# Two transformer layers with attention, expert routing and mixture-of-experts feed-forward

A Trainium2 kernel in raw Bass, and a series of changes to it. Each change is traced through the code, then its result is given.

The kernel runs two layers over 8 batches of 256 tokens with width 256, as a chain of blocks in which each engine has its own instruction stream and counted semaphores order the engines. `project_block` forms the projections, `attend_block` the attention, and `route_block` picks two experts per token and writes row numbers to `m["slot"]` and `m["slot_back"]`. The Pool queue then scatters token rows by indirect DMA into a DRAM buffer sorted by expert, the expert blocks compute on that buffer, and indirect gathers bring the results back into `back`. The scatters, and the gathers in `experts1_block`, alternate between two semaphores, and each waits until all earlier transfers on its own semaphore have landed. The gathers in `project_block` have one semaphore per batch, and `rows_here` is raised when a batch is complete.

## The inputs

The reference program's inputs, by name, type and shape:

~~~text
x: float32 [8, 256, 256]
ctx_1024: float32 [8, 256, 256]
mask_BxSxS2_bf0: bool [8, 256, 256]
L0_xattn_Wq: float32 [256, 256]
L0_xattn_Wk: float32 [256, 256]
L0_xattn_Wv: float32 [256, 256]
L0_xattn_Wout: float32 [256, 256]
L0_xattn_b_out: float32 [256]
L0_ffn_Wg: float32 [256, 16]
L0_ffn_bg: float32 [16]
L0_ffn_bias: float32 [16]
L0_ffn_W1: float32 [16, 256, 512]
L0_ffn_b1: float32 [16, 512]
L0_ffn_W2: float32 [16, 512, 256]
L0_ffn_b2: float32 [16, 256]
L1_xattn_Wq: float32 [256, 256]
L1_xattn_bq: float32 [256]
L1_xattn_Wk: float32 [256, 256]
L1_xattn_bk: float32 [256]
L1_xattn_Wv: float32 [256, 256]
L1_xattn_bv: float32 [256]
L1_xattn_Wo: float32 [256, 256]
L1_xattn_bo: float32 [256]
L1_ffn_ln_g: float32 [256]
L1_ffn_ln_b: float32 [256]
L1_ffn_Wr: float32 [256, 7]
L1_ffn_W1: float32 [7, 256, 1024]
L1_ffn_W3: float32 [7, 256, 1024]
L1_ffn_W2: float32 [7, 1024, 256]
L1_ffn_W1s: float32 [256, 1024]
L1_ffn_W3s: float32 [256, 1024]
L1_ffn_W2s: float32 [1024, 256]
~~~

## The kernel

This version passes the check below. Parts that the changes do not touch are left out, as marked.

~~~python
from contextlib import ExitStack, contextmanager
import numpy as np
import concourse.bass as bass
from concourse import mybir
F32 = mybir.dt.float32
F32R = mybir.dt.float32r
BF16 = mybir.dt.bfloat16
I32 = mybir.dt.int32
U32 = mybir.dt.uint32
U8 = mybir.dt.uint8
ALU = mybir.AluOpType
ACT = mybir.ActivationFunctionType
AX = mybir.AxisListType
P = 128
B, S, D = 8, 256, 256
T = B * S
NT = T // P
TPB = S // P
DC = D // P
H = 16
DK = D // H
HPC = P // DK
LN_EPS = 1e-5
PARTS = 3
STACK_Q = (0, 0, 0, 1, 1, 2)
STACK_K = (0, 1, 2, 0, 1, 0)
KS = len(STACK_Q) * DK
G = 4
KT = KS + 2 * G
NG = H // G
ROWS = P // G
MASKED = -1e30
FLOOR = -1e25
E0, F0 = 16, 512
FC0 = F0 // P
W0 = DC * F0 + FC0 * D
NB0 = 2 * T // P + E0
# ... lines 38 to 41 left out
XT = -(-CAP // P)
ROWS1 = E1 * CAP + XT * P
LAST = CAP - (XT - 1) * P
HALF = XT // 2 * P
OUT_OF_RANGE = 1e6
@contextmanager
def signals(nc, resting):
    mine = []
    def signal(name):
        mine.append(nc.alloc_semaphore(name=name))
        return mine[-1]
    yield signal
    nc.clear_and_free_semaphores(mine)
    again = [nc.alloc_semaphore(name=s.name + "_rest", num=s.num) for s in mine]
    while resting:
        nc.release_semaphore(resting.pop())
    resting += again
def alloc(nc, ctx):
    def sb(name, shape, dt=F32):
        return ctx.enter_context(nc.sbuf_tensor(name, shape, dt))
# ... lines 62 to 71 left out
    m["slot"] = sb("slot", [P, 2, NT], U32)
    m["slot_back"] = sb("slot_back", [P, 2, NT], U32)
    m["block_expert"] = sb("block_expert", [P, NB0], I32)
    return m
# ... lines 76 to 78 left out
        def _(pool):
            pool.memset(m["ident"][:], 0.0)
            pool.memset(m["ones"][:], 1.0)
            pool.memset(m["before"][:], 1.0)
            pool.memset(m["minus"][:], 0.0)
            pool.drain()
            pool.affine_select(out=m["ident"][:], in_=m["ident"][:], compare_op=ALU.not_equal, fill=1.0,
                               base=0, pattern=[[-1, P]], channel_multiplier=1)
            pool.affine_select(out=m["before"][:], in_=m["before"][:], compare_op=ALU.is_gt, fill=0.0,
                               base=0, pattern=[[1, P]], channel_multiplier=-1)
            for part in range(2):
                pool.drain()
                pool.affine_select(out=m["minus"][:], in_=m["minus"][:], compare_op=ALU.not_equal, fill=-1.0,
                                   base=-(KS + part * G), pattern=[[-1, G], [0, S]], channel_multiplier=1)
            pool.drain()
            pool.tensor_copy(m["identb"][:], m["ident"][:])
# ... lines 95 to 102 left out
def primed(eng, *signals):
    for s in signals:
        eng.sem_inc(s, 1)
def done(n):
    return n + 2
def before(n):
    return n + 1
def project_block(nc, m, layer, W, parts_dram, q_from=None, kv_from=None, vals=None, stacks=None, scatter=None, masks=None):
# ... lines 111 to 114 left out
    with ctx:
        def sb(name, shape, dt=F32):
            return ctx.enter_context(nc.sbuf_tensor(f"{name}_{tag}", shape, dt))
        signal = ctx.enter_context(signals(nc, m["resting"]))
        def sem(name):
            return signal(f"{name}_{tag}")
        def sems(name):
            return [sem(f"{name}{j}") for j in range(2)]
        def sems2(name):
# ... lines 124 to 139 left out
        ps = ctx.enter_context(nc.psum_tensor(f"proj_ps_{tag}", [P, 8, 512], F32))
        KB, VB, TB, QB = 0, 2, 4, 6
        w_loaded = sem("w_loaded")
        x_loaded, back_loaded, rows_here = sems("x_loaded"), [sem(f"back_loaded{n}") for n in range(B)], sem("rows_here")
        var_ready, root_ready = sem("var_ready"), sem("root_ready")
        ctx_loaded = sems("ctx_loaded")
        h_ready, turned, hT_ready = sems("h_ready"), sems("turned"), sems("hT_ready")
        k_made, v_made, q_made = sems("k_made"), sems("v_made"), sems("q_made")
        k_taken, v_taken, q_taken = sems("k_taken"), sems("v_taken"), sems("q_taken")
        high_ready, parts_ready, parts_stored = sems2("high_ready"), sems2("parts_ready"), sems2("parts_stored")
        parts_free = sems("parts_free")
        if masks:
            flags = sb("flags", [P, 2, B, TPB, S], U8)
            later = sb("later", [P, 2, TPB, S], BF16)
        slots_filled, stack_loaded, flags_loaded = sems("slots_filled"), sem("stack_loaded"), sem("flags_loaded")
        block = ctx.enter_context(nc.Block())
        matrices = ([(wk, "Wk"), (wv, "Wv")] if 1 in kinds else []) + ([(wq, "Wq")] if 0 in kinds else [])
        weights = 16 * (len(matrices) + (3 if biased else 0))
        def next_one(i, j):
            return (i, 1) if j == 0 else (i + 1, 0)
        @block.sync
        def _(sp):
            def load_ctx(i, j):
                src = kv_from.rearrange("(c p) t -> p c t", p=P)
                at = src[:, :, bass.ds((2 * i + j) * S, S)]
                sp.wait_ge(v_made[j], before(i))
                sp.dma_start(cst[:, j, :, :], at).then_inc(ctx_loaded[j], 16)
# ... lines 167 to 171 left out
            for q, (dst, name) in enumerate(matrices):
                sp.dma_start(dst[:], W[name].rearrange("(c p) n -> p c n", p=P)).then_inc(w_loaded, 16)
                if x is not None and q == 0:
                    load_x(0)
            if biased:
# ... lines 177 to 182 left out
            def pair(i, more):
                for j in range(2):
                    if more and 1 in kinds:
                        load_ctx(i + 1, j)
                    for w in kinds:
# ... lines 188 to 197 left out
            with sp.Fori(0, B // 2 - 1) as i:
                pair(i, True)
            pair(B // 2 - 1, False)
        @block.gpsimd
        def _(pool):
            if masks:
# ... lines 204 to 206 left out
                for w in range(2):
                    pool.dma_start(flags[:, w], masks[w].rearrange("b (t p) k -> p b t k", p=P)).then_inc(flags_loaded, 16)
                pool.memset(later[:], 0.0)
                pool.drain()
                for t in range(TPB):
                    pool.affine_select(out=later[:, 0, t], in_=later[:, 0, t], compare_op=ALU.is_ge, fill=MASKED,
                                       base=t * P, pattern=[[-1, S]], channel_multiplier=1)
                    pool.affine_select(out=later[:, 1, t], in_=later[:, 1, t], compare_op=ALU.is_ge, fill=MASKED,
                                       base=-t * P, pattern=[[1, S]], channel_multiplier=-1)
                pool.wait_ge(flags_loaded, 32)
                for n in range(B):
                    pool.tensor_scalar(shut[:, :, n], flags[:, :, n], MASKED, None, ALU.mult)
                pool.drain()
                for n in range(B):
                    pool.tensor_tensor(shut[:, :, n], shut[:, :, n], later[:], ALU.add)
            if scatter:
                rows, to = scatter
                for c in range(2):
                    for t in range(NT):
                        if c * NT + t >= 2:
                            pool.wait_ge(slots_filled[t % 2], 16 * ((c * NT + t) // 2))
                        pool.indirect_dma_start(to, bass.IndirectOffsetOnAxis(ap=m["slot"][:, c, t:t + 1], axis=0),
                                                rows[:, t, :], None, bounds_check=to.shape[0] - 1,
                                                oob_is_err=False).then_inc(slots_filled[t % 2], 16)
                for filled in slots_filled:
                    pool.wait_ge(filled, 16 * NT)
            if ye is not None:
                for n in range(B):
                    for t in range(TPB):
                        for c in range(2):
                            at = m["slot_back"][:, c, n * TPB + t:n * TPB + t + 1]
                            pool.indirect_dma_start(back[:, n, t, c], None, ye, bass.IndirectOffsetOnAxis(ap=at, axis=0)).then_inc(back_loaded[n], 16)
                    if n:
                        pool.wait_ge(back_loaded[n - 1], 16 * 2 * TPB)
                        pool.sem_inc(rows_here, 1)
                pool.wait_ge(back_loaded[B - 1], 16 * 2 * TPB)
                pool.sem_inc(rows_here, 1)
        @block.vector
        def _(dve):
            primed(dve, *h_ready)
            if biased:
                primed(dve, *v_taken)
# ... lines 249 to 292 left out
            def pair(i, more):
                for j in range(2):
# ... lines 295 to 299 left out
                    if 1 in kinds:
                        split(i, j, 1)
                    if biased and 1 in kinds:
                        dve.wait_ge(v_made[j], done(i))
                        out = vals[:, bass.ds((2 * i + j) * TPB, TPB), :, :]
# ... lines 305 to 314 left out
            with dve.Fori(0, B // 2 - 1) as i:
                pair(i, True)
            pair(B // 2 - 1, False)
        @block.scalar
        def _(act):
# ... lines 320 to 363 left out
            if stacks:
                for w in kinds:
                    act.wait_ge(parts_stored[0][w], 16 * DC)
                load_stack(act, stacks, 0, parts_dram, 0, stack_loaded)
            pair(B // 2 - 1, False)
            if stacks:
                act.wait_ge(stack_loaded, 16 * 2 * len(STACK_Q))
        @block.tensor
        def _(pe):
# ... lines 373 to 410 left out
            with pe.Fori(0, B // 2 - 1) as i:
                pair(i, True)
            pair(B // 2 - 1, False)
def load_stack(eng, stacks, j, parts_dram, n, loaded):
    for w in range(2):
        for r, part in enumerate((STACK_Q, STACK_K)[w]):
            src = parts_dram[w, part].rearrange("(h d) t -> d h t", d=DK)[:, :, bass.ds(n * S, S)]
            eng.dma_start(stacks[w][r * DK:(r + 1) * DK, j], src).then_inc(loaded, 16)
def lead(eng, signal, n):
    eng.sem_inc(signal, n)
def free(u):
    return u + 1
def ready(u, n=0):
    return u + 1 + n
def attend_block(nc, m, layer, W, shut, parts_dram, stacks, vals, fill):
    causal = shut is not None
    ctx = ExitStack()
    with ctx:
        def sb(name, shape, dt=F32):
            return ctx.enter_context(nc.sbuf_tensor(f"{name}_{layer}", shape, dt))
        signal = ctx.enter_context(signals(nc, m["resting"]))
        def sem(name):
            return signal(f"{name}_{layer}")
        def sems(name, n=2):
            return [sem(f"{name}{j}") for j in range(n)]
        RING = 2
# ... lines 437 to 451 left out
        ps = ctx.enter_context(nc.psum_tensor(f"att_ps_{layer}", [P, 8, 512], F32))
        SB, TB, OB, MB, XB = 0, 2, 4, 6, 7
        wo_loaded = sem("wo_loaded")
        bo_loaded, bo_joined, zeros_stored = sem("bo_loaded"), sem("bo_joined"), sem("zeros_stored")
        stacks_loaded = sems("stacks_loaded")
        v_ready = sem("v_ready")
        scored, reduced = sem("scored"), sem("reduced")
# ... lines 459 to 464 left out
        AHEAD = 2 * H
        UNITS = [(0, 0, 4), (1, 0, 2), (1, 2, 2)] if causal else [(t, x, 2) for t in range(TPB) for x in (0, 2)]
        NU = len(UNITS)
        WIDE = S + P if causal else 2 * S
# ... lines 469 to 482 left out
        def batches(eng, batch):
            batch(0, 0, 0, True, False)
            with eng.Fori(0, B // 2 - 1) as i:
                batch(2 * i + 1, 1, i, False, False)
                batch(2 * i + 2, 0, i + 1, False, False)
            batch(B - 1, 1, B // 2 - 1, False, True)
        def by_query(at):
            return ps[:, OB + at[3] % 2, S:2 * S].rearrange("p (t x r) -> p t x r", t=TPB, x=G)
        @block.sync
        def _(sp):
            load_stack(sp, stacks, 1, parts_dram, 1, stacks_loaded[1])
            sp.dma_start(bo[:], W["bo"].partition_broadcast(P)).then_inc(bo_loaded, 16)
            sp.dma_start(wo[:], W["Wo"].rearrange("(c p) n -> p c n", p=P)).then_inc(wo_loaded, 16)
            with sp.Fori(0, B // 2 - 1) as i:
                for j in range(2):
                    n = 2 * i + 2 + j
                    sp.wait_ge(scoredT, (n + 1) * H)
                    load_stack(sp, stacks, j, parts_dram, n, stacks_loaded[j])
        @block.gpsimd
        def _(pool):
            pool.memset(v[:], 1.0)
            pool.drain()
            def values(n, j):
                for t in range(TPB):
                    last = pool.tensor_copy(v[:, j, t, :, 0:DK], vals[:, bass.ds(n * TPB + t, 1), :, :].rearrange("p a h d -> p (a h) d"))
                last.then_inc(v_ready, 1)
            values(0, 0)
            values(1, 1)
            if fill:
                pool.memset(zeros[:], 0.0)
            pool.drain()
            pool.wait_ge(bo_loaded, 16)
            pool.tensor_tensor(m["xres"][:], m["xres"][:], bo[:].unsqueeze(1).to_broadcast([P, NT, D]), ALU.add).then_inc(bo_joined, 1)
            zero_parts = [buf.rearrange("r d -> (r d)").rearrange("(p f) -> p f", p=P) for buf in fill]
            def clear_rows(n):
                for part in zero_parts:
                    cols = part.shape[1] // B
                    pool.dma_start(part[:, bass.ds(n * cols, cols)], zeros[:, 0:cols]).then_inc(zeros_stored, 16)
            clear_rows(0)
            clear_rows(1)
            with pool.Fori(0, B // 2 - 1) as i:
                for j in range(2):
                    n = 2 * i + 2 + j
                    pool.wait_ge(valued, (n - 1) * NG + 2)
                    values(n, j)
                    clear_rows(n)
            if fill:
                pool.wait_ge(zeros_stored, 16 * len(fill) * B)
        @block.vector
        def _(dve):
# ... lines 533 to 577 left out
            def batch(n, j, r, first, last):
                for g in range(NG):
                    at = (n, j, r, g)
                    more, started = not (last and g == NG - 1), not (first and g == 0)
                    if more:
                        for u in range(NU):
                            reduce(after(at), u)
                            if u == 0 and g == 3 and not first:
                                residual(n - 1)
                        tops(after(at))
                    elif g == 3:
                        residual(n - 1)
                    if started:
                        normalize(prior(at))
                    if g == 3 and not first:
                        statistics(n - 1)
                        aggregate(n - 1)
# ... lines 595 to 605 left out
        def _(act):
            lead(act, exped, RING)
            def take(at):
                g = at[3]
                act.wait_ge(valued, ready(group(at), 2))
                act.wait_ge(normed, free(group(at)))
                act.activation(o[:, g % 2], ps[:, OB + g % 2, 0:S], ACT.Copy).then_inc(o_ready, 1)
            def take_all(n):
                act.wait_ge(all_turned, n + 1)
                act.activation(oT[:].rearrange("p c s -> p (c s)"), ps[:, XB, :], ACT.Copy).then_inc(all_taken, 1)
            def batch(n, j, r, first, last):
                for g in range(NG):
                    at = (n, j, r, g)
                    act.wait_ge(top_turned, ready(group(at)))
                    act.activation(qs[KS:KT, j, g * G:(g + 1) * G, :], ps[KS:KT, MB, 0:S].unsqueeze(1).to_broadcast([2 * G, G, S]),
                                   ACT.Copy).then_inc(row_ready, 1)
                    if not (first and g == 0):
                        take(prior(at))
                    act.wait_ge(valued, free(group(at)))
                    for x in range(G):
                        act.wait_ge(scoredT, ready(n * H + g * G + x, AHEAD))
                        act.activation(probs[:, g % 2, x, 0:WIDE], ps[:, TB + x % RING, 0:WIDE], ACT.Exp, scale=DK ** -0.5).then_inc(exped, 1)
                    if g == 1 and not first:
                        take_all(n - 1)
            batches(act, batch)
            take((B - 1, 1, None, NG - 1))
            take_all(B - 1)
        @block.tensor
        def _(pe):
            lead(pe, valued, 2)
            lead(pe, scoredT, AHEAD)
            def score(at, u):
                n, j, r, g = at
                qt, x0, heads = UNITS[u]
                if g == 0 and u == 0:
                    if not (isinstance(n, int) and n == 0):
                        pe.wait_ge(stacks_loaded[j], 16 * len(STACK_Q) * 2 * (r + j))
# ... lines 643 to 742 left out
def route_block(nc, m, layer, E, a, hall):
    ctx = ExitStack()
    with ctx:
        def sb(name, shape, dt=F32):
            return ctx.enter_context(nc.sbuf_tensor(f"{name}_r{layer}", shape, dt))
        signal = ctx.enter_context(signals(nc, m["resting"]))
        def sem(name):
            return signal(f"{name}_r{layer}")
        def sems(name, n=2):
            return [sem(f"{name}{j}") for j in range(n)]
        capped = layer == 1
# ... lines 754 to 786 left out
        ps = ctx.enter_context(nc.psum_tensor(f"route_ps_{layer}", [P, 8, 512], F32))
        TB, LB, RB, CB = 0, 2, 3, 4
        w_loaded, const_ready = sem("w_loaded"), sem("const_ready")
        var_ready, root_ready = sem("var_ready"), sem("root_ready")
        h_ready, turned, hT_ready = sems("h_ready"), sems("turned"), sems("hT_ready")
        logits_made = sems("logits_made")
        kept_copy = sems("kept_copy")
        gap_ready, gap_exp = sem("gap_ready"), sem("gap_exp")
        sums_ready, ranks_made = sem("sums_ready"), sem("ranks_made")
# ... lines 796 to 798 left out
        def _(sp):
            sp.dma_start(wr[:], a["Wr" if capped else "Wg"].rearrange("(c p) e -> p c e", p=P)).then_inc(w_loaded, 16)
            for x, name in enumerate(("ln_g", "ln_b") if capped else ("bg", "bias")):
                dst = lng if capped else bias
                sp.dma_start(dst[:, x, :], a[name].partition_broadcast(P)).then_inc(w_loaded, 16)
        @block.gpsimd
        def _(pool):
            def small(out, pattern, base=0, channel=0):
                return pool.iota(out, pattern=pattern, base=base, channel_multiplier=channel,
                                 allow_small_or_imprecise_dtypes=True)
            primed(pool, *kept_copy)
            small(fall[:], [[-1, E]], base=E)
            small(rise[:], [[1, E]])
            small(steps[:], [[P, NT]])
            small(blocks[:], [[1, NB0]])
            small(upto[:], [[-1, E], [1, E]])
            pool.drain()
            pool.tensor_scalar(upto[:], upto[:], 0.0, None, ALU.is_le).then_inc(const_ready, 1)
            with pool.Fori(0, B // 2) as i:
                for j in range(2):
                    pool.wait_ge(h_ready[j], done(i))
                    pool.tensor_copy(hall[:, bass.ds((2 * i + j) * TPB, TPB), :], hs[:, j]).then_inc(kept_copy[j], 1)
        @block.scalar
        def _(act):
            primed(act, *hT_ready)
            rstd_steps_scalar(act, m, var_ready, root_ready)
            with act.Fori(0, B // 2) as i:
                for j in range(2):
                    act.wait_ge(turned[j], done(i))
                    act.wait_ge(logits_made[j], before(i))
                    act.activation(hT[:, j].rearrange("p c s -> p (c s)"), ps[:, TB + j, :], ACT.Copy).then_inc(hT_ready[j], 1)
            act.wait_ge(gap_ready, 1)
            act.activation(e2[:], e2[:], ACT.Exp).then_inc(gap_exp, 1)
        @block.tensor
        def _(pe):
# ... lines 834 to 855 left out
            with pe.Fori(0, B // 2 - 1) as i:
                pair(i, True)
            pair(B // 2 - 1, False)
            pe.wait_ge(sums_ready, 1)
            picks = pick[:].rearrange("p c t e -> p (c t e)")
            incl = sums[:, 0].rearrange("p n e -> p (n e)")
            pe.matmul(ps[:, RB, 0:N2 * E], m["before"][:], picks, start=True, stop=False, skip_group_check=True)
            pe.matmul(ps[:, RB, E:N2 * E], m["ones"][:], incl[:, 0:(N2 - 1) * E], start=False, stop=True, skip_group_check=True)
            pe.matmul(ps[:, CB, 0:E], m["ones"][:], incl[:, (N2 - 1) * E:N2 * E], start=True, stop=True).then_inc(ranks_made, 1)
        @block.vector
        def _(dve):
# ... lines 867 to 896 left out
            def then(ins):
                dve.drain()
            def over_tiles(ap):
                return ap.unsqueeze(1).to_broadcast([P, NT, E])
            src = logits
            for c in range(2):
# ... lines 903 to 928 left out
            picks = pick[:].rearrange("p c t e -> p (c t) e")
            def over_all(ap):
                return ap.unsqueeze(1).to_broadcast([P, N2, E])
            if capped:
                then(dve.tensor_tensor(work[:], ranks, picks, ALU.mult))
# ... lines 934 to 940 left out
                then(dve.tensor_tensor(home[:], slotf[:], kept[:], ALU.mult))
                dve.tensor_copy(m["slot_back"][:].rearrange("p c t -> p (c t)"), home[:])
                then(dve.tensor_scalar(kept[:], kept[:], -OUT_OF_RANGE, OUT_OF_RANGE, ALU.mult, ALU.add))
                then(dve.tensor_tensor(slotf[:], slotf[:], kept[:], ALU.add))
                dve.tensor_copy(m["slot"][:].rearrange("p c t -> p (c t)"), slotf[:])
            else:
# ... lines 947 to 955 left out
                then(dve.tensor_reduce(pos[:], work[:], AX.X, ALU.add))
                dve.tensor_copy(m["slot_back"][:].rearrange("p c t -> p (c t)"), pos[:])
                dve.tensor_copy(m["slot"][:].rearrange("p c t -> p (c t)"), pos[:])
                then(dve.tensor_tensor(past[:], last_blk[:].unsqueeze(1).to_broadcast([P, NB0, E]), blocks[:].unsqueeze(2).to_broadcast([P, NB0, E]), ALU.is_le))
# ... lines 960 to 962 left out
def experts0_block(nc, m, a, xe, ye):
    ctx = ExitStack()
    with ctx:
        def sb(name, shape, dt=F32):
            return ctx.enter_context(nc.sbuf_tensor(f"{name}_e0", shape, dt))
        signal = ctx.enter_context(signals(nc, m["resting"]))
        def sem(name):
            return signal(f"{name}_e0")
        def sems(name, n):
            return [sem(f"{name}{j}") for j in range(n)]
        RING = 4
# ... lines 974 to 980 left out
        ps = ctx.enter_context(nc.psum_tensor("e0_ps", [P, 8, 512], F32))
        XB, HB, YB = 0, 2, 4
        b_loaded = sem("b_loaded")
        w_loaded, x_loaded, y_stored = sems("w_loaded", RING), sems("x_loaded", RING), sems("y_stored", RING)
        turned, xT_ready, hid_made, hid_ready = sem("turned"), sem("xT_ready"), sem("hid_made"), sem("hid_ready")
        y_made, y_ready, y_free = sem("y_made"), sem("y_ready"), sem("y_free")
        block = ctx.enter_context(nc.Block())
        TURNED, MADE, Y_MADE = RING, 2, RING
# ... lines 989 to 995 left out
        def _(sp):
            sp.dma_start(b1[:], a["b1"]).then_inc(b_loaded, 16)
            sp.dma_start(b2[:].rearrange("p e d -> p (e d)"), a["b2"].rearrange("e d -> (e d)").partition_broadcast(P)).then_inc(b_loaded, 16)
            with sp.Fori(0, NB0 // RING) as i:
                for j in range(RING):
                    n = RING * i + j
                    e = sp.value_load(m["block_expert"][0:1, bass.ds(n, 1)], min_val=0, max_val=E0 - 1)
                    sp.wait_ge(turned, free(n))
                    sp.dma_start(x[:, j], xe[bass.ds(n * P, P), :]).then_inc(x_loaded[j], 16)
                    sp.wait_ge(y_made, free(n))
                    sp.dma_start(w[:, j], a["W_0"][bass.ds(e, 1)].rearrange("a p f -> p (a f)")).then_inc(w_loaded[j], 16)
        @block.gpsimd
        def _(pool):
            lead(pool, y_free, RING)
            def store(i, j):
                n = RING * i + j
                pool.wait_ge(y_ready, ready(n, 2))
                pool.dma_start(ye[bass.ds(n * P, P), :], y[:, j]).then_inc(y_stored[j], 16)
            def landed(i, j):
                pool.wait_ge(y_stored[j], 16 * (i + 1))
                pool.sem_inc(y_free, 1)
            store(0, 0)
            store(0, 1)
            with pool.Fori(0, NB0 // RING - 1) as i:
                for j in range(RING):
                    store(*at(i, j + 2))
                    landed(i, j)
            last = NB0 // RING - 1
            for j in range(RING):
                if j + 2 < RING:
                    store(last, j + 2)
                landed(last, j)
        @block.scalar
        def _(act):
            lead(act, hid_ready, 2)
            act.wait_ge(b_loaded, 32)
            with act.Fori(0, NB0 // RING) as i:
                for j in range(RING):
                    n = RING * i + j
                    e = act.value_load(m["block_expert"][0:1, bass.ds(n, 1)], min_val=0, max_val=E0 - 1)
                    act.wait_ge(hid_made, ready(n, MADE))
                    act.wait_ge(y_made, free(n) + Y_MADE - 2)
                    for f in range(FC0):
                        last = act.activation(hid[:, j % 2, f, :], ps[:, HB + j % 2, f * P:(f + 1) * P], ACT.Relu,
                                              bias=b1[:, bass.ds(e, 1), f])
                    last.then_inc(hid_ready, 1)
        @block.vector
        def _(dve):
            lead(dve, y_ready, 2)
            lead(dve, xT_ready, 2)
            dve.wait_ge(b_loaded, 32)
            def take_rows(i, j):
                n = RING * i + j
                dve.wait_ge(turned, ready(n, TURNED))
                dve.wait_ge(hid_made, free(n))
                dve.tensor_copy(xT[:, j % 2].rearrange("p c s -> p (c s)"), ps[:, XB + j % 2, 0:DC * P]).then_inc(xT_ready, 1)
            def take_sums(i, j):
                n = RING * i + j
                e = dve.value_load(m["block_expert"][0:1, bass.ds(n, 1)], min_val=0, max_val=E0 - 1)
                dve.wait_ge(y_made, ready(n, Y_MADE))
                dve.wait_ge(y_free, free(n))
                dve.tensor_tensor(y[:, j], ps[:, YB + j % 2, 0:D], b2[:, bass.ds(e, 1), :].rearrange("p a d -> p (a d)"),
                                  ALU.add).then_inc(y_ready, 1)
            def round_of(i, more):
                for j in range(RING):
                    if j + 2 < RING or more:
                        take_rows(*at(i, j + 2))
                    take_sums(i, j)
            take_rows(0, 0)
            take_rows(0, 1)
            with dve.Fori(0, NB0 // RING - 1) as i:
                round_of(i, True)
            round_of(NB0 // RING - 1, False)
        @block.tensor
        def _(pe):
# ... lines 1071 to 1106 left out
            with pe.Fori(0, NB0 // RING - 1) as i:
                round_of(i, True)
            round_of(NB0 // RING - 1, False)
def experts1_block(nc, m, a, hall, xe, ye, out):
    ctx = ExitStack()
    with ctx:
        def sb(name, shape, dt=F32):
            return ctx.enter_context(nc.sbuf_tensor(f"{name}_e1", shape, dt))
        signal = ctx.enter_context(signals(nc, m["resting"]))
        def sem(name):
            return signal(f"{name}_e1")
        def sems(name, n=2):
            return [sem(f"{name}{j}") for j in range(n)]
        ROUNDS = XT // 2
        UN = 2 * FC1
# ... lines 1122 to 1124 left out
        staged = sb("staged", [P, DC, XT * P])
        xT = sb("xT", [P, 2, DC, XT * P], F32R)
        act_a = sb("act_a", [P, 2, HALF])
        hid = sb("hid", [P, 2, HALF])
        hidp = sb("hidp", [P, 2, 2, HALF], F32R)
        y = sb("y", [P, XT, D])
        back = sb("back", [P, NT, 2, D])
        ps = ctx.enter_context(nc.psum_tensor("e1_ps", [P, 8, 512], F32))
        AB, BB, YB, XB = 0, 2, 4, 7
        assert XT == 6
        w_loaded = sems("w_loaded")
        w_high, w_cut = sem("w_high"), sem("w_cut")
        shared_stored, slots_filled = sem("shared_stored"), sems("slots_filled")
        x_loaded, x_turned, x_staged = sem("x_loaded"), sem("x_turned"), sem("x_staged")
        x_high, x_cut = sem("x_high"), sem("x_cut")
        first_done, silu_ready, mixed = sem("first_done"), sem("silu_ready"), sem("mixed")
        hid_high, hid_cut, second_done = sem("hid_high"), sem("hid_cut"), sem("second_done")
        y_taken = [sem("y_taken_scalar"), sem("y_taken_vector")]
        y_stored, y_free = sem("y_stored"), sem("y_free")
        back_loaded, joined, out_stored = sems("back_loaded"), sem("joined"), sem("out_stored")
        block = ctx.enter_context(nc.Block())
        chunks = a["W_1"].rearrange("e f p n -> (e f) p n")
        class Lot:
            def __init__(self, v, tiles=None):
                self.v, self.tiles = v, tiles
                self.count = XT if tiles is None else len(tiles)
                self.first_row = [0, XT // 2 * P]
                self.rows = [self.count // 2 * P, (self.count // 2 * P) if tiles else CAP - XT // 2 * P]
        SHARED = [range(0, XT), range(XT, NT - XT), range(NT - XT, NT)]
        START = Lot(0, SHARED[0])
        THEN, LAST_LOT = Lot(E1 + 1, SHARED[1]), Lot(E1 + 2, SHARED[2])
        def lots(eng, body):
# ... lines 1157 to 1163 left out
        TURN_AT = {UN // 2 - 2: 0, UN // 2: 1, UN // 2 + 2: 2}
        TURN_LATE = {UN - 5: 0, UN - 4: 1, UN - 3: 2}
        assert len(TURN_AT) == len(TURN_LATE) == ROUNDS
        def turns(lot, u, following):
            r = (TURN_LATE if lot is START else TURN_AT).get(u)
            return r if following and r in rounds_of(following) else None
        def rounds_of(lot):
            return range(lot.count // 2)
# ... lines 1172 to 1176 left out
        def _(sp):
# ... lines 1178 to 1180 left out
            load(0, 0, 0)
            for half in range(2):
                t, row = XT + half * THEN.count // 2, E1 * CAP + THEN.first_row[half]
                sp.dma_start(xe[row:row + XT // 2 * P, :].rearrange("(n p) d -> p n d", p=P),
                             hall[:, t:t + XT // 2]).then_inc(shared_stored, 16)
            def body(lot, row, following, previous):
                v = lot.v
                rows_before = FC1 - 2 if lot is START else 2
                for c in range(1, rows_before):
                    load(v * FC1, c, row(c))
                if lot is START:
                    sp.wait_ge(shared_stored, 32)
                    for filled in slots_filled:
                        sp.wait_ge(filled, 16 * NT)
                if lot not in (THEN, LAST_LOT):
                    sp.wait_ge(x_turned, (v + 1) * ROUNDS + 1)
                    sp.dma_start(x[:], xe[bass.ds(v * CAP, XT * P), :].rearrange("(n p) d -> p n d", p=P)).then_inc(x_loaded, 16)
                for c in range(rows_before, FC1 + (following is not None)):
                    load(v * FC1, c, row(c))
            lots(sp, body)
            dst = out.rearrange("(n p) d -> p n d", p=P)
            done_tiles = LAST_LOT.tiles[0]
            sp.wait_ge(joined, 1)
            sp.dma_start(dst[:, 0:done_tiles], m["xres"][:, 0:done_tiles]).then_inc(out_stored, 16)
            sp.wait_ge(joined, 2)
            sp.dma_start(dst[:, done_tiles:NT], m["xres"][:, done_tiles:NT]).then_inc(out_stored, 16)
            sp.wait_ge(out_stored, 32)
        @block.gpsimd
        def _(pool):
            for c in range(2):
                for t in range(NT):
                    if c * NT + t >= 2:
                        pool.wait_ge(slots_filled[t % 2], 16 * ((c * NT + t) // 2))
                    pool.indirect_dma_start(xe, bass.IndirectOffsetOnAxis(ap=m["slot"][:, c, t:t + 1], axis=0),
                                            hall[:, t, :], None, bounds_check=xe.shape[0] - 1,
                                            oob_is_err=False).then_inc(slots_filled[t % 2], 16)
            primed(pool, y_free)
            with pool.Fori(0, E1) as e:
                for taken in y_taken:
                    pool.wait_ge(taken, done(e + 1))
                full = (XT - 1) * P
                pool.dma_start(ye[bass.ds(e * CAP, full), :].rearrange("(n p) d -> p n d", p=P), y[:, 0:XT - 1]).then_inc(y_stored, 16)
                pool.dma_start(ye[bass.ds(e * CAP + full, LAST), :], y[0:LAST, XT - 1]).then_inc(y_stored, 16)
                pool.wait_ge(y_stored, 32 * (e + 1))
                pool.sem_inc(y_free, 1)
            for t in range(NT):
                for c in range(2):
                    if t:
                        pool.wait_ge(back_loaded[c], 16 * t)
                    pool.indirect_dma_start(back[:, t, c], None, ye,
                                            bass.IndirectOffsetOnAxis(ap=m["slot_back"][:, c, t:t + 1], axis=0)).then_inc(back_loaded[c], 16)
        @block.scalar
        def _(act):
            primed(act, y_taken[0])
            def weights_high(n, c):
                act.wait_ge(w_loaded[c % 2], 16 * ((n + c - c % 2) // 2 + 1) if isinstance(n, int) else 16 * (n // 2 + c // 2 + 1))
                act.wait_ge(second_done, (n + c) * 2 + 2)
                act.activation(wp[:, c % 2, 0], w[:, c % 2], ACT.Copy).then_inc(w_high, 1)
            weights_high(0, 0)
            def rows_high(lot, half):
                act.wait_ge(x_staged, ready(lot.v * ROUNDS + staged_by(lot, half), 1))
                act.activation(xT[:, 0, :, halves(lot, half)], staged[:, :, halves(lot, half)], ACT.Copy).then_inc(x_high, 1)
            def take_y(lot, bank):
# ... lines 1244 to 1249 left out
            def body(lot, row, following, previous):
                v = lot.v
                for u in range(UN):
# ... lines 1253 to 1258 left out
                    act.activation(hidp[:, u % 2, 0, 0:n], hid[:, u % 2, 0:n], ACT.Copy).then_inc(hid_high, 1)
                    if u == 0 and previous and not previous.tiles:
                        take_y(previous, 1)
                    if following and u == UN - 2:
                        rows_high(following, 0)
                    if u % 2 == 0 and u // 2 + 1 < FC1 + (following is not None):
                        weights_high(v * FC1, u // 2 + 1)
                    if following:
# ... lines 1267 to 1275 left out
        def _(dve):
# ... lines 1277 to 1320 left out
            def body(lot, row, following, previous):
                v = lot.v
                for u in range(UN):
# ... lines 1324 to 1328 left out
                    dve.tensor_tensor(hidp[:, u % 2, 1, 0:n], hid[:, u % 2, 0:n], hidp[:, u % 2, 0, 0:n].bitcast(F32),
                                      ALU.subtract).then_inc(hid_cut, 1)
                    if u == 0 and previous:
                        finish(previous)
                    if following and u == UN - 2:
                        rows_rest(following, 0)
                    if u % 2 == 0 and u // 2 + 1 < FC1 + (following is not None):
                        weights_rest(v * FC1, u // 2 + 1)
                    if following:
                        if turns(lot, u, following) is not None:
                            stage(following, turns(lot, u, following))
                        if u == UN - 1:
                            rows_rest(following, 1)
                    else:
                        if u == 0:
                            for loaded in back_loaded:
                                dve.wait_ge(loaded, 16 * NT)
                        if u % 2:
                            routed_join((u - 1, u))
                if not following:
                    dve.drain()
                    dve.sem_inc(joined, 1)
                    finish(lot)
                    dve.drain()
                    dve.sem_inc(joined, 1)
            lots(dve, body)
        PASSES = ((0, 0), (0, 1), (1, 0))
        @block.tensor
        def _(pe):
# ... lines 1358 to 1372 left out
            def first(lot, u):
# ... lines 1374 to 1380 left out
                for b, bank in enumerate((AB, BB)):
                    for d in range(DC):
                        for q, (pw, px) in enumerate(PASSES):
                            last = pe.matmul(ps[:, bank + u % 2, 0:n], wp[:, c % 2, pw, (b * DC + d) * P:(b * DC + d + 1) * P],
                                             xT[:, px, d, t0:t0 + n], start=d == 0 and q == 0, stop=d == DC - 1 and q == len(PASSES) - 1)
                last.then_inc(first_done, 1)
            def second(lot, u):
# ... lines 1388 to 1392 left out
                for t in range(lot.count // 2):
# ... lines 1394 to 1396 left out
                    for q, (pw, px) in enumerate(PASSES):
                        last = pe.matmul(out, hidp[:, u % 2, px, t * P:t * P + rows], wp[:, c % 2, pw, 2 * DC * P:],
                                         start=c == 0 and q == 0 and tile % 2 == 0, stop=c == FC1 - 1 and q == len(PASSES) - 1,
                                         skip_group_check=True)
                last.then_inc(second_done, 1)
# ... lines 1402 to 1415 left out
def two_layers(nc, a, out, stop=99):
    with ExitStack() as ctx:
        m = alloc(nc, ctx)
        xe0 = nc.dram_tensor("rows0", (ROWS0, D), F32, kind="Internal").ap()
        xe1 = nc.dram_tensor("rows1", (ROWS1, D), F32, kind="Internal").ap()
        ye0 = nc.dram_tensor("done0", (ROWS0, D), F32, kind="Internal").ap()
        ye1 = nc.dram_tensor("done1", (E1 * CAP, D), F32, kind="Internal").ap()
        W = [{n: a[f"{n}_{layer}"] for n in ("Wq", "Wk", "Wv", "Wo", "bq", "bk", "bv", "bo") if f"{n}_{layer}" in a} for layer in range(2)]
        parts = [nc.dram_tensor(f"parts_{layer}", (2, PARTS, D, T), BF16, kind="Internal").ap() for layer in range(2)]
        setup_block(nc, m)
        stack_shape = [KT, 2, H, S]
        with nc.sbuf_tensor("vals_0", [P, NT, H, DK], F32) as vals, nc.sbuf_tensor("qs_0", stack_shape, BF16) as qs, \
                nc.sbuf_tensor("ks_0", stack_shape, BF16) as ks, nc.sbuf_tensor("shut", [P, 2, B, TPB, S], BF16) as shut:
# ... lines 1429 to 1433 left out
        if stop > 3:
            with nc.sbuf_tensor("vals_1", [P, NT, H, DK], F32) as vals:
                with nc.sbuf_tensor("hall_0", [P, NT, D], F32) as hall:
# ... lines 1437 to 1439 left out
                with nc.sbuf_tensor("qs_1", stack_shape, BF16) as qs, nc.sbuf_tensor("ks_1", stack_shape, BF16) as ks:
# ... lines 1441 to 1443 left out
        if stop > 6:
            with nc.sbuf_tensor("hall_1", [P, NT, D], F32) as hall:
# ... lines 1446 to 1449 left out
def store_block(nc, m, out):
    with ExitStack() as ctx:
        out_stored = ctx.enter_context(signals(nc, m["resting"]))("out_stored")
        block = ctx.enter_context(nc.Block())
        @block.sync
        def _(sp):
            sp.dma_start(out.rearrange("(n p) d -> p n d", p=P), m["xres"][:]).then_inc(out_stored, 16)
            sp.wait_ge(out_stored, 16)
def lay_out(i):
    c = np.ascontiguousarray
    mask = i["mask_BxSxS2_bf0"]
    a = {
# ... lines 1462 to 1470 left out
        "W_0": c(np.concatenate([
            i["L0_ffn_W1"].reshape(E0, DC, P, F0).transpose(0, 2, 1, 3).reshape(E0, P, DC * F0),
            i["L0_ffn_W2"].reshape(E0, FC0, P, D).transpose(0, 2, 1, 3).reshape(E0, P, FC0 * D)], axis=2)),
        "b1": c(i["L0_ffn_b1"].reshape(E0, FC0, P).transpose(2, 0, 1)),
        "b2": i["L0_ffn_b2"],
# ... lines 1476 to 1478 left out
    w1, w3 = (w.reshape(E1 + 2, DC, P, FC1, P).transpose(0, 3, 2, 1, 4).reshape(E1 + 2, FC1, P, DC * P) for w in (w1, w3))
    a["W_1"] = c(np.concatenate([w1, w3, w2.reshape(E1 + 2, FC1, P, D)], axis=3))
    return {k: c(v) for k, v in a.items()}
def kernel(**inputs):
    from concourse import bacc
    from concourse.bass_utils import run_bass_kernel_spmd
    nc = bacc.Bacc("TRN2", target_bir_lowering=False, num_devices=1)
    arrays = lay_out({k: np.asarray(v) for k, v in inputs.items()})
    args = {k: nc.dram_tensor(f"in_{k}", v.shape, mybir.dt.from_np(v.dtype), kind="ExternalInput").ap() for k, v in arrays.items()}
    out = nc.dram_tensor("out", (T, D), F32, kind="ExternalOutput").ap()
# ... lines 1489 to 1492 left out
~~~

## The check

Each version is built for the chip and then run in the instruction-level simulator with its race detector on. The run must end, and the outputs must be finite and agree with the reference within bounds. A version can fail by a data race (a PSUM bank conflict among them), a semaphore race, a deadlock, NaN or inf, wrong values, a read of memory that it has not written, or a refusal by the build. The simulator fills memory that was never written with NaN and refuses most reads of bytes that still belong to an earlier tile.

## Change 1, to the kernel above

~~~diff
--- before.py
+++ after.py
@@ -22,6 +22,7 @@
 HPC = P // DK
 LN_EPS = 1e-5
 PARTS = 3
+IN_FLIGHT = 2
 STACK_Q = (0, 0, 0, 1, 1, 2)
 STACK_K = (0, 1, 2, 0, 1, 0)
 KS = len(STACK_Q) * DK
@@ -233,6 +234,8 @@
             if ye is not None:
                 for n in range(B):
                     for t in range(TPB):
+                        if n and t == 0:
+                            pool.wait_ge(back_loaded[n - 1], 16 * TPB)
                         for c in range(2):
                             at = m["slot_back"][:, c, n * TPB + t:n * TPB + t + 1]
                             pool.indirect_dma_start(back[:, n, t, c], None, ye, bass.IndirectOffsetOnAxis(ap=at, axis=0)).then_inc(back_loaded[n], 16)
@@ -1134,14 +1137,14 @@
         assert XT == 6
         w_loaded = sems("w_loaded")
         w_high, w_cut = sem("w_high"), sem("w_cut")
-        shared_stored, slots_filled = sem("shared_stored"), sems("slots_filled")
+        shared_stored, slots_filled = sem("shared_stored"), sem("slots_filled")
         x_loaded, x_turned, x_staged = sem("x_loaded"), sem("x_turned"), sem("x_staged")
         x_high, x_cut = sem("x_high"), sem("x_cut")
         first_done, silu_ready, mixed = sem("first_done"), sem("silu_ready"), sem("mixed")
         hid_high, hid_cut, second_done = sem("hid_high"), sem("hid_cut"), sem("second_done")
         y_taken = [sem("y_taken_scalar"), sem("y_taken_vector")]
         y_stored, y_free = sem("y_stored"), sem("y_free")
-        back_loaded, joined, out_stored = sems("back_loaded"), sem("joined"), sem("out_stored")
+        back_loaded, joined, out_stored = sem("back_loaded"), sem("joined"), sem("out_stored")
         block = ctx.enter_context(nc.Block())
         chunks = a["W_1"].rearrange("e f p n -> (e f) p n")
         class Lot:
@@ -1190,8 +1193,7 @@
                     load(v * FC1, c, row(c))
                 if lot is START:
                     sp.wait_ge(shared_stored, 32)
-                    for filled in slots_filled:
-                        sp.wait_ge(filled, 16 * NT)
+                    sp.wait_ge(slots_filled, 16 * 2 * NT)
                 if lot not in (THEN, LAST_LOT):
                     sp.wait_ge(x_turned, (v + 1) * ROUNDS + 1)
                     sp.dma_start(x[:], xe[bass.ds(v * CAP, XT * P), :].rearrange("(n p) d -> p n d", p=P)).then_inc(x_loaded, 16)
@@ -1209,11 +1211,11 @@
         def _(pool):
             for c in range(2):
                 for t in range(NT):
-                    if c * NT + t >= 2:
-                        pool.wait_ge(slots_filled[t % 2], 16 * ((c * NT + t) // 2))
+                    if c * NT + t >= IN_FLIGHT:
+                        pool.wait_ge(slots_filled, 16 * (c * NT + t + 1 - IN_FLIGHT))
                     pool.indirect_dma_start(xe, bass.IndirectOffsetOnAxis(ap=m["slot"][:, c, t:t + 1], axis=0),
                                             hall[:, t, :], None, bounds_check=xe.shape[0] - 1,
-                                            oob_is_err=False).then_inc(slots_filled[t % 2], 16)
+                                            oob_is_err=False).then_inc(slots_filled, 16)
             primed(pool, y_free)
             with pool.Fori(0, E1) as e:
                 for taken in y_taken:
@@ -1225,10 +1227,10 @@
                 pool.sem_inc(y_free, 1)
             for t in range(NT):
                 for c in range(2):
-                    if t:
-                        pool.wait_ge(back_loaded[c], 16 * t)
+                    if 2 * t + c >= IN_FLIGHT:
+                        pool.wait_ge(back_loaded, 16 * (2 * t + c + 1 - IN_FLIGHT))
                     pool.indirect_dma_start(back[:, t, c], None, ye,
-                                            bass.IndirectOffsetOnAxis(ap=m["slot_back"][:, c, t:t + 1], axis=0)).then_inc(back_loaded[c], 16)
+                                            bass.IndirectOffsetOnAxis(ap=m["slot_back"][:, c, t:t + 1], axis=0)).then_inc(back_loaded, 16)
         @block.scalar
         def _(act):
             primed(act, y_taken[0])
@@ -1341,8 +1343,7 @@
                             rows_rest(following, 1)
                     else:
                         if u == 0:
-                            for loaded in back_loaded:
-                                dve.wait_ge(loaded, 16 * NT)
+                            dve.wait_ge(back_loaded, 16 * 2 * NT)
                         if u % 2:
                             routed_join((u - 1, u))
                 if not following:
~~~

The change puts all scatters and all gathers of `experts1_block` on one semaphore each, limits those in flight with `IN_FLIGHT`, and adds a wait between batches of gathers in `project_block`. Two things are to be checked: whether each wait below the issued total on `slots_filled` or `back_loaded` has one settled meaning, and whether the waits for `16 * 2 * NT` cover every transfer before `xe` and `back` are read.

With `S` = 256 and `P` = 128, `TPB` is 2. In `project_block` each batch issues `2 * TPB` = 4 gathers on its own `back_loaded[n]`, 64 increments in all. At n = 1, t = 0 the new `pool.wait_ge(back_loaded[n - 1], 16 * TPB)` asks for 32 while all four are issued and none has been waited for. The Trainium skill's page "DMA: Bandwidth & Descriptors" states that sixteen engines each post +1 independently, and that transfers sharing a semaphore can fill each other's count. The 32 may come from the t = 0 pair, the t = 1 pair, or eight from each gather. This is a semaphore race. A chip would lose no data, since `rows_here` still waits for 64.

`experts1_block` repeats the fault: scatter 2 waits for 16 on `slots_filled` with two scatters in flight. That block stores `out` and comes later, so `project_block` is met first.

The waits for `16 * 2 * NT` = 512 equal 32 transfers times 16, so they do cover everything; the race stands regardless.

Verdict: it fails with a semaphore race.

Result: the version failed with a semaphore race.

~~~text
SemaphoreRace: Pool (I-4701) waits for semaphore $140 back_loaded0_1q >= 32, which can be met by Pool (I-4689) (incremented it to 16), Pool (I-4692) (incremented it to 32) and also by Pool (I-4695) (incremented it to 48), Pool (I-4698) (incremented it to 64): on hardware the wait may pass after either.
~~~

## Change 2, to the kernel above

~~~diff
--- before.py
+++ after.py
@@ -151,7 +151,7 @@
         if masks:
             flags = sb("flags", [P, 2, B, TPB, S], U8)
             later = sb("later", [P, 2, TPB, S], BF16)
-        slots_filled, stack_loaded, flags_loaded = sems("slots_filled"), sem("stack_loaded"), sem("flags_loaded")
+        slots_filled, stack_loaded, flags_loaded = sem("slots_filled"), sem("stack_loaded"), sem("flags_loaded")
         block = ctx.enter_context(nc.Block())
         matrices = ([(wk, "Wk"), (wv, "Wv")] if 1 in kinds else []) + ([(wq, "Wq")] if 0 in kinds else [])
         weights = 16 * (len(matrices) + (3 if biased else 0))
@@ -223,13 +223,10 @@
                 rows, to = scatter
                 for c in range(2):
                     for t in range(NT):
-                        if c * NT + t >= 2:
-                            pool.wait_ge(slots_filled[t % 2], 16 * ((c * NT + t) // 2))
                         pool.indirect_dma_start(to, bass.IndirectOffsetOnAxis(ap=m["slot"][:, c, t:t + 1], axis=0),
                                                 rows[:, t, :], None, bounds_check=to.shape[0] - 1,
-                                                oob_is_err=False).then_inc(slots_filled[t % 2], 16)
-                for filled in slots_filled:
-                    pool.wait_ge(filled, 16 * NT)
+                                                oob_is_err=False).then_inc(slots_filled, 16)
+                pool.wait_ge(slots_filled, 16 * 2 * NT)
             if ye is not None:
                 for n in range(B):
                     for t in range(TPB):
@@ -1134,14 +1131,14 @@
         assert XT == 6
         w_loaded = sems("w_loaded")
         w_high, w_cut = sem("w_high"), sem("w_cut")
-        shared_stored, slots_filled = sem("shared_stored"), sems("slots_filled")
+        shared_stored, slots_filled = sem("shared_stored"), sem("slots_filled")
         x_loaded, x_turned, x_staged = sem("x_loaded"), sem("x_turned"), sem("x_staged")
         x_high, x_cut = sem("x_high"), sem("x_cut")
         first_done, silu_ready, mixed = sem("first_done"), sem("silu_ready"), sem("mixed")
         hid_high, hid_cut, second_done = sem("hid_high"), sem("hid_cut"), sem("second_done")
         y_taken = [sem("y_taken_scalar"), sem("y_taken_vector")]
         y_stored, y_free = sem("y_stored"), sem("y_free")
-        back_loaded, joined, out_stored = sems("back_loaded"), sem("joined"), sem("out_stored")
+        back_loaded, joined, out_stored = sem("back_loaded"), sem("joined"), sem("out_stored")
         block = ctx.enter_context(nc.Block())
         chunks = a["W_1"].rearrange("e f p n -> (e f) p n")
         class Lot:
@@ -1190,8 +1187,7 @@
                     load(v * FC1, c, row(c))
                 if lot is START:
                     sp.wait_ge(shared_stored, 32)
-                    for filled in slots_filled:
-                        sp.wait_ge(filled, 16 * NT)
+                    sp.wait_ge(slots_filled, 16 * 2 * NT)
                 if lot not in (THEN, LAST_LOT):
                     sp.wait_ge(x_turned, (v + 1) * ROUNDS + 1)
                     sp.dma_start(x[:], xe[bass.ds(v * CAP, XT * P), :].rearrange("(n p) d -> p n d", p=P)).then_inc(x_loaded, 16)
@@ -1209,11 +1205,9 @@
         def _(pool):
             for c in range(2):
                 for t in range(NT):
-                    if c * NT + t >= 2:
-                        pool.wait_ge(slots_filled[t % 2], 16 * ((c * NT + t) // 2))
                     pool.indirect_dma_start(xe, bass.IndirectOffsetOnAxis(ap=m["slot"][:, c, t:t + 1], axis=0),
                                             hall[:, t, :], None, bounds_check=xe.shape[0] - 1,
-                                            oob_is_err=False).then_inc(slots_filled[t % 2], 16)
+                                            oob_is_err=False).then_inc(slots_filled, 16)
             primed(pool, y_free)
             with pool.Fori(0, E1) as e:
                 for taken in y_taken:
@@ -1225,10 +1219,8 @@
                 pool.sem_inc(y_free, 1)
             for t in range(NT):
                 for c in range(2):
-                    if t:
-                        pool.wait_ge(back_loaded[c], 16 * t)
                     pool.indirect_dma_start(back[:, t, c], None, ye,
-                                            bass.IndirectOffsetOnAxis(ap=m["slot_back"][:, c, t:t + 1], axis=0)).then_inc(back_loaded[c], 16)
+                                            bass.IndirectOffsetOnAxis(ap=m["slot_back"][:, c, t:t + 1], axis=0)).then_inc(back_loaded, 16)
         @block.scalar
         def _(act):
             primed(act, y_taken[0])
@@ -1341,8 +1333,7 @@
                             rows_rest(following, 1)
                     else:
                         if u == 0:
-                            for loaded in back_loaded:
-                                dve.wait_ge(loaded, 16 * NT)
+                            dve.wait_ge(back_loaded, 16 * 2 * NT)
                         if u % 2:
                             routed_join((u - 1, u))
                 if not following:
~~~

The change gives the scatters of both blocks and the gathers of `experts1_block` one semaphore per group, and removes the waits between successive transfers. Two things are to be checked: whether the indirect transfers now in flight together touch no bytes that need an order among them, and whether the waits for `16 * 2 * NT` on `slots_filled` and `back_loaded` precede every use of the transferred rows.

The scatters write the rows named in `m["slot"]`. `m["before"]` is one only where the column exceeds the partition, so the first rank matmul counts strictly earlier tokens of a tile; the second adds `incl[:, 0:(N2 - 1) * E]` one tile further on. Two picks of one expert therefore differ in rank and row, and picks of different experts differ in row because the buffer is sorted by expert. Dropped picks get `OUT_OF_RANGE` added and `bounds_check` skips them. The sources are only read. Each gather writes its own `back[:, t, c]`, and `ye` is complete before the first, since `pool.wait_ge(y_stored, 32 * (e + 1))` covers both stores of every expert. No pair of transfers in flight needs an order.

`NT` is 16, so each group has 32 transfers and 512 increments, exactly `16 * 2 * NT`; no smaller count is awaited. In `project_block` the pool stream waits for it behind the last scatter, and `experts0_block`, which loads those rows, is a later block. In `experts1_block` SP waits in `START` before its first load from `xe`, with later loads behind it on that stream. The vector engine waits at u = 0 of the last lot, ahead of `routed_join` at u = 1.

Verdict: it passes the check.

Result: the version passed the check.

## Change 3, to the kernel above

~~~diff
--- before.py
+++ after.py
@@ -151,7 +151,7 @@
         if masks:
             flags = sb("flags", [P, 2, B, TPB, S], U8)
             later = sb("later", [P, 2, TPB, S], BF16)
-        slots_filled, stack_loaded, flags_loaded = sems("slots_filled"), sem("stack_loaded"), sem("flags_loaded")
+        slots_filled, stack_loaded, flags_loaded = sem("slots_filled"), sem("stack_loaded"), sem("flags_loaded")
         block = ctx.enter_context(nc.Block())
         matrices = ([(wk, "Wk"), (wv, "Wv")] if 1 in kinds else []) + ([(wq, "Wq")] if 0 in kinds else [])
         weights = 16 * (len(matrices) + (3 if biased else 0))
@@ -223,13 +223,10 @@
                 rows, to = scatter
                 for c in range(2):
                     for t in range(NT):
-                        if c * NT + t >= 2:
-                            pool.wait_ge(slots_filled[t % 2], 16 * ((c * NT + t) // 2))
                         pool.indirect_dma_start(to, bass.IndirectOffsetOnAxis(ap=m["slot"][:, c, t:t + 1], axis=0),
                                                 rows[:, t, :], None, bounds_check=to.shape[0] - 1,
-                                                oob_is_err=False).then_inc(slots_filled[t % 2], 16)
-                for filled in slots_filled:
-                    pool.wait_ge(filled, 16 * NT)
+                                                oob_is_err=False).then_inc(slots_filled, 16)
+                pool.wait_ge(slots_filled, 16 * 2 * NT)
             if ye is not None:
                 for n in range(B):
                     for t in range(TPB):
~~~

The change puts all scatters of `project_block` on one `slots_filled` semaphore, issues them without waits between them, and waits once for the total at the end. Two things are to be checked: whether the `2 * NT` scatters may be in flight together without an order among their writes to `to`, and whether `16 * 2 * NT` on `slots_filled` is reached only when every scatter has landed.

`T` is 2048 and `NT` 16, so the two loops issue 32 scatters, each sending `rows[:, t, :]` to the rows of `to` that `m["slot"][:, c, t:t + 1]` names. `rows` and `m["slot"]` are only read by them. In `route_block` the first rank matmul uses `m["before"]`, which is one only where the column exceeds the partition, and so counts strictly earlier tokens; the second adds `incl` shifted by one tile of `E` columns. Two picks of one expert thus have different ranks and rows, picks of different experts differ in row because the buffer is sorted by expert, and no two scatters write the same bytes of `to`. Their landing order is free.

Each scatter adds 16 to the single `slots_filled`, so the total is 32 × 16 = 512. The only wait on it is `pool.wait_ge(slots_filled, 16 * 2 * NT)`, also 512. The Trainium skill's DMA page says that each of the sixteen engines posts its +1 after its own data, so 512 needs every increment of every scatter. The pool stream cannot pass that line earlier, and `experts0_block`, which loads these rows, is a later block. `experts1_block` keeps its own pair of semaphores.

Verdict: it passes the check.

Result: the version passed the check.
